# Two pre-norm transformer layers with causal and windowed attention over four sequences

A Trainium2 kernel in raw Bass, and a series of changes to it. Each change is traced through the code, then its result is given.

The kernel runs eight layer passes, two for each of four sequences: even passes use causal attention, odd passes use a windowed one, and each is followed by a gated feed-forward block with integer weights. TensorE multiplies into the three-slot `ring` and into `opsum`. ScalarE and VectorE evacuate these and, with GpSimd, split values into high and low parts and do normalisation, softmax and residual adds. TensorE, VectorE, ScalarE and GpSimd each walk the same list `plan.events` for a layer. Dependences between engines, and most within one, are carried by semaphores; within the layer passes their thresholds are running counts over all layers.

## The inputs

The reference program's inputs, by name, type and shape:

~~~text
L0_attn_a_x: float32 [4, 1024, 256]
L0_attn_a_W1: float32 [256, 768]
L0_attn_a_b1: float32 [768]
L0_attn_a_Wp: float32 [256, 256]
L0_attn_a_bp: float32 [256]
L0_attn_b_Wq: float32 [256, 256]
L0_attn_b_Wk: float32 [256, 256]
L0_attn_b_Wv: float32 [256, 256]
L0_attn_b_Wo: float32 [256, 256]
L0_attn_b_last_k_init: float32 [63, 16, 16]
L0_attn_b_last_v_init: float32 [63, 16, 16]
L0_ffn_w_gate: int32 [768, 256]
L0_ffn_w_up: int32 [768, 256]
L0_ffn_w_down: int32 [256, 768]
~~~

## The kernel

This version passes the check below. Parts that the changes do not touch are left out, as marked.

~~~python
from contextlib import ExitStack
import numpy as np
import concourse.bass as bass
from concourse import mybir
P = 128
B, S, E = 4, 1024, 256
HEADS, DH = 16, 16
GROUPS, HG = 4, 4
W = 64
HIDDEN = 768
NT = S // P
HALF = S // 2
KPAD = W + S + W
SP_ROWS = 6 * DH
MAX_ROWS = SP_ROWS + 2
Q_PART = (0, 1, 0, 1, 2, 0)
K_PART = (0, 0, 1, 1, 0, 2)
M_HID = HIDDEN // P
EPS = 1e-5
QSCALE = 0.25
DEQUANT = float(np.float32(1.0 / 127.0))
MASKED = -1.0e30
RING = 3
V_FIRST = 4
ALU = mybir.AluOpType
ACT = mybir.ActivationFunctionType
AX = mybir.AxisListType
# ... lines 28 to 31 left out
class Plan:
    def __init__(self, causal):
        self.causal = causal
        self.vt = NT if causal else NT + 1
# ... lines 36 to 49 left out
    def units(self, tile, width):
        per = 4 if width <= 256 else 2 if width <= 512 else 1
        return [(tile, h, per, 1024 // per) for h in range(0, HG, per)]
    def a_width(self, i):
        return P * (i + 1) if self.causal else P + W
    def queries(self, j):
        if self.causal:
            return P * j, S
        return max(0, P * j - W), min(S, P * j + P)
    def b_width(self, j):
        return self.queries(j)[1] - self.queries(j)[0]
# ... lines 61 to 180 left out
PLANS = (Plan(True), Plan(False)) * B
def running(counts):
    return [sum(counts[:n]) for n in range(len(counts) + 1)]
A_BASE = running([GROUPS * p.n_a for p in PLANS])
B_BASE = running([GROUPS * p.n_b for p in PLANS])
V_BASE = running([GROUPS * p.n_j for p in PLANS])
MASKED_BASE = running([GROUPS * p.n_j if p.causal else 0 for p in PLANS])
VT = (NT, NT + 1) * B
VT_BASE = running(VT)
LAYERS = 2 * B
COPIED, NORMED = 2 * GROUPS - 2, 2 * GROUPS
GU_SLOT = (0, 2, 0, 2, 1, 0, 2, 1, 0, 2, 1, 0)
def layers_kernel(nc, x, att_a, att_b, b_qk, b_v, wp_a, wp_b, b_p, w_gu, w_dn, k_init, v_init, out):
    img_qkv = [nc.dram_tensor(f"img_qkv{a}", [P, 3072], F32, kind="Internal").ap() for a in range(2)]
    img_wp = [nc.dram_tensor(f"img_wp{a}", [P, 1024], F32, kind="Internal").ap() for a in range(2)]
    img_gu = nc.dram_tensor("img_gu", [P, 6144], F32, kind="Internal").ap()
    ones_dram = nc.dram_tensor("ones_dram", [2, HEADS * KPAD], BF16, kind="Internal").ap()
    with ExitStack() as ctx:
        where = [16512]
        def region(size):
            at = where[0]
            where[0] += (size + 31) // 32 * 32
            assert where[0] <= nc.sbuf_usable_end, where[0]
            return at
        def at(name, address, shape, dt):
            return nc.alloc_sbuf_tensor_at(name, shape, dt, offset=address)
        def sb(name, shape, dt):
            n = int(np.prod(shape[1:])) * (2 if dt == BF16 else 4)
            return at(name, region(n), shape, dt)
        def sem(name):
            return ctx.enter_context(nc.semaphore(name))
        ring = ctx.enter_context(nc.psum_tensor("ring", [P, RING, 2, 512], F32))
        opsum = ctx.enter_context(nc.psum_tensor("opsum", [P, 2, 512], F32))
        X = sb("X", [P, NT, E], F32)
        r_xt = region(18432 + 12288)
        xt_hi = at("xt_hi", r_xt, [P, 2, KPAD], F32R)
        xt_lo = at("xt_lo", r_xt + 2 * KPAD * 4, [P, 2, KPAD], F32R)
        t32 = at("t32", r_xt + 18432, [P, 2, HALF], F32)
        rest = at("rest", r_xt + 18432 + 4096, [P, 4, HALF], F32)
        wp_sb = at("wp_sb", r_xt + 18432, [P, 2, 512], F32R)
        o_hi = at("o_hi", r_xt + 18432 + 8192, [P, 2, HALF], F32R)
        r_z = region(73728)
        q_st = at("q_st", r_z, [MAX_ROWS, HEADS, S], BF16)
        k_st = at("k_st", r_z + HEADS * S * 2, [MAX_ROWS, HEADS, KPAD], BF16)
# ... lines 225 to 240 left out
        V = sb("V", [P, NT + 1, HEADS, DH, 2], F32)
# ... lines 242 to 259 left out
        v_pre = sb("v_pre", [W, E], F32)
        k_pre = sb("k_pre", [P, 2, 3, W], BF16)
        stats = sb("stats", [P, NT, 6], F32)
        mv = sb("mv", [P, NT, 2], F32)
        std = sb("std", [P, NT], F32)
        rstd = sb("rstd", [P, NT], F32)
        sums = sb("sums", [P, 2, 16], F32)
        rsum = sb("rsum", [P, 2, 16], F32)
        table = sb("table", [P, 9], F32)
        second = sb("second", [P, 2], F32)
        wide = sb("wide", [1, 1], I32)
        k_raw = at("k_raw", r_p, [P, 2, W], F32)
        k_res = at("k_res", r_p + 1024, [P, 2, 2, W], F32)
# ... lines 273 to 285 left out
        s_dve = sem("dve_setup")
        s_ones = sem("ones_stored")
        arrived = sem("engines_arrived")
        go_on = {n: sem(f"go_on_{n}") for n in ("pool", "dve", "act", "pe")}
        out_stored = sem("out_stored")
        names = {}
        for n in ("x_in qkv_in wp_in gu_in ones_in kpads stats_done aggr_done std_done rstd_done xn_done "
                  "turned xhi_done xlo_done qk_ready qk_evac part_hi part_rest part_mid part_lo stack0 stack1 stack2 "
                  "v_ready v_done masked direct a_ready a_max t_ready peak_hi peak_done peak_rows "
                  "b_ready exp_done pv_done o_copied sums_out0 sums_out1 rsum_done rsum_back0 rsum_back1 "
                  "bcast_done on_f on_hi_done on_lo_done packed0 packed1 x_bias proj_ready res_done "
                  "gu_ready gate_done hid_done h_hi_done h_lo_done table_in").split():
            names[n] = sem(n)
        (x_in, qkv_in, wp_in, gu_in, ones_in, kpads, stats_done, aggr_done, std_done, rstd_done, xn_done,
         turned, xhi_done, xlo_done, qk_ready, qk_evac, part_hi, part_rest, part_mid, part_lo, stack0, stack1, stack2,
         v_ready, v_done, masked, direct, a_ready, a_max, t_ready, peak_hi, peak_done, peak_rows,
         b_ready, exp_done, pv_done, o_copied, sums_out0, sums_out1, rsum_done, rsum_back0, rsum_back1,
         bcast_done, on_f, on_hi_done, on_lo_done, packed0, packed1, x_bias, proj_ready, res_done,
         gu_ready, gate_done, hid_done, h_hi_done, h_lo_done, table_in) = names.values()
        stack_in = (stack0, stack1, stack2)
        sums_out = (sums_out0, sums_out1)
# ... lines 307 to 312 left out
        def set_up(eng, go):
            eng.sem_inc(arrived, 1)
            eng.wait_ge(go, 1)
            eng.sem_clear(go)
        def split_at(n):
            i, width = n % 2, weights[n][1]
            if n == 3:
                return (raw[n][:].rearrange("p (m c) -> p m c", m=M_HID),
                        w_dn_sb[:, :, 0:256], w_dn_sb[:, :, 256:512])
            return raw[n][:], st_hi[i][:, 0:width], st_lo[i][:, 0:width]
        def stored_before(n):
            return 64 * len([m for m in range(n % 2, n, 2) if m != 3])
        def flat(slot):
            return ring[:, slot, :, :].rearrange("p a c -> p (a c)")
        def heads_of(slot, unit, width):
            return flat(slot).rearrange("p (h c) -> p h c", c=unit[3])[:, 0:unit[2], 0:width]
        def part_of(n):
            heads, h, which = n // 4, n // 2 % 2, n % 2
            if which == 0:
                return q_part[:, heads, :, HALF * h:HALF * h + HALF]
            return k_part[:, heads, :, cols(h)]
        def proj_bank(t):
            return (ring[:, 2, 0, :], ring[:, 2, 1, :], opsum[:, 0, :])[t % 3]
        def normed(g):
            return osb if g == GROUPS - 1 else onf
        def cols(h):
            return slice(W + HALF * h, W + HALF * h + HALF)
        @block.gpsimd
        def _(pool):
# ... lines 342 to 366 left out
            for a in range(LAYERS):
                causal = a % 2 == 0
                for n in range(8):
                    pool.wait_ge(part_mid, 8 * a + n + 1)
                    part = part_of(n)
                    pool.tensor_tensor(part[:, 2, :], rest[:, n % 4, :], part[:, 1, :],
                                       ALU.subtract).then_inc(part_lo, 1)
                if causal:
                    pool.wait_ge(x_in, 8 * a + 16)
                    pool.wait_ge(out_stored, 16 * a)
                    pool.tensor_tensor(X[:], x_next[:], bias_p[:, None, :].to_broadcast([P, NT, E]),
                                       ALU.add).then_inc(x_bias, 1)
                    pool.wait_ge(x_bias, a + 1)
                    pool.memset(onf[:], 0.0).then_inc(x_bias, 1)
                plan = PLANS[a]
                for e in plan.events:
                    kind, g, k = e
                    if kind == "H":
                        pool.wait_ge(on_hi_done, NORMED * a + plan.nth[e] + 1)
                        o = normed(g)[:, k, :]
                        pool.tensor_tensor(o.bitcast(F32R), o, o_hi[:, k, :].bitcast(F32),
                                           ALU.subtract).then_inc(on_lo_done, 1)
                    elif causal and kind == "B" and k + 1 in plan.b_upto:
                        j = plan.b_units[k][0]
                        pool.wait_ge(exp_done, B_BASE[a] + g * plan.n_b + k + 1)
                        block = probs[:, (g * plan.n_j + j) % 2, :, 0:P]
                        pool.affine_select(out=block, in_=block, compare_op=ALU.is_ge, fill=0.0, base=0,
                                           pattern=[[0, HG], [1, P]],
                                           channel_multiplier=-1).then_inc(masked, 1)
                if causal:
                    pool.wait_ge(pv_done, V_BASE[a + 1])
                    pool.tensor_copy(k_part[:, :, :, 0:W], k_pre[:]).then_inc(kpads, 1)
                    pool.memset(k_part[:, :, :, W + S:], 0.0).then_inc(kpads, 1)
                for k in range(12):
                    n, m = divmod(k, M_HID)
                    pool.wait_ge(h_hi_done, 12 * a + k + 1)
                    c = slice(HALF * n, HALF * n + HALF)
                    pool.tensor_tensor(h_lo[:, m, c], hid[:, k % 2, :], h_hi[:, m, c].bitcast(F32),
                                       ALU.subtract).then_inc(h_lo_done, 1)
        @block.vector
        def _(dve):
            def stats_of(n, t):
                src = x_next if n % 4 == 3 else X
                if n % 4 < 3:
                    dve.wait_ge(res_done, NT * n + t + 1)
                dve.bn_stats(stats[:, t, :], src[:, t, :]).then_inc(stats_done, 1)
                dve.wait_ge(stats_done, NT * (n + 1) + t + 1)
                dve.bn_aggr(mv[:, t, :], stats[:, t, :]).then_inc(aggr_done, 1)
            def scale(n, h):
                src = x_next if n % 4 == 3 else X
                base = n + 1
                dve.wait_ge(std_done, 2 * base + h + 1)
                dve.reciprocal(rstd[:, 4 * h:4 * h + 4], std[:, 4 * h:4 * h + 4]).then_inc(rstd_done, 1)
                dve.wait_ge(rstd_done, 2 * base + h + 1)
                if 2 * base + h:
                    dve.wait_ge(turned, 2 * base + h)
                for t in range(4 * h, 4 * h + 4):
                    dve.tensor_scalar(xn[:, t % 4, :], src[:, t, :], mv[:, t, 0:1], rstd[:, t:t + 1],
                                      ALU.subtract, ALU.mult).then_inc(xn_done, 1)
            def second_part(h, base):
                dve.wait_ge(xhi_done, 2 * base + h + 1)
                dve.tensor_tensor(xt_lo[:, :, cols(h)], ring[:, h, :, :], xt_hi[:, :, cols(h)].bitcast(F32),
                                  ALU.subtract).then_inc(xlo_done, 1)
            def residual(n, t, psum):
                dve.wait_ge(proj_ready, NT * n + t + 1)
                dve.tensor_tensor(X[:, t, :], X[:, t, :], psum[:, 0:E], ALU.add).then_inc(res_done, 1)
            def parts(a, n):
                dve.wait_ge(part_hi, 8 * a + n + 1)
                if n >= 4:
                    dve.wait_ge(part_lo, 8 * a + n - 3)
                part = part_of(n)
                dve.tensor_tensor(rest[:, n % 4, :], t32[:, n % 2, :], part[:, 0, :],
                                  ALU.subtract).then_inc(part_rest, 1)
                dve.wait_ge(part_rest, 8 * a + n + 1)
                dve.tensor_copy(part[:, 1, :], rest[:, n % 4, :]).then_inc(part_mid, 1)
            def attention(a):
                plan = PLANS[a]
                for e in plan.events:
                    kind, g, k = e
                    if kind == "Q":
                        if not plan.causal and (g, k) == (0, 1):
                            second_part(1, 2 * a)
                        for which in range(2):
                            parts(a, 4 * g + 2 * k + which)
                    elif kind == "A":
                        i, h, heads, _ = unit = plan.a_units[k]
                        dve.wait_ge(a_ready, A_BASE[a] + g * plan.n_a + k + 1)
                        dve.tensor_reduce(peak[:, g % 2, :].rearrange("p (h i) -> p h i", i=NT)[:, h:h + heads, i],
                                          heads_of(plan.slot[e], unit, plan.a_width(i)),
                                          AX.X, ALU.max).then_inc(a_max, 1)
                    elif kind == "T":
                        n = 4 * a + g
                        dve.wait_ge(t_ready, n + 1)
                        if n:
                            dve.wait_ge(peak_rows, 32 * n)
                        src = ring[0:32, plan.slot[e], 0, 0:P]
                        dve.tensor_scalar(peak_b[:, 0, :], src, -1.0, None, ALU.mult).then_inc(peak_hi, 1)
                        dve.wait_ge(peak_hi, n + 1)
                        dve.scalar_tensor_tensor(out=peak_b[:, 1, :], in0=src, scalar=-1.0,
                                                 in1=peak_b[:, 0, :], op0=ALU.mult,
                                                 op1=ALU.subtract).then_inc(peak_done, 1)
                    elif kind == "R":
                        dve.wait_ge(sums_out[k], 16 * ((GROUPS - 1) * a + g + 1))
                        dve.reciprocal(rsum[:, k, :], sums[:, k, :]).then_inc(rsum_done, 1)
                    elif kind == "M":
                        dve.wait_ge(rsum_back[k], 16 * ((GROUPS - 1) * a + g + 1))
                        dve.stream_shuffle(onf[:, k, :], onf[:, k, :], [0] * 32).then_inc(bcast_done, 1)
                        dve.wait_ge(bcast_done, NORMED * a + plan.nth[e] + 1)
                        dve.tensor_tensor(onf[:, k, :], osb[:, k, :], onf[:, k, :], ALU.mult).then_inc(on_f, 1)
                    elif kind == "D":
                        dve.wait_ge(pv_done, V_BASE[a] + plan.n_j * g + plan.last[k] + 1)
                        dve.wait_ge(on_f, NORMED * a + plan.nth["M", g - 1, k] + 1)
                        dve.stream_shuffle(osb[:, k, :], opsum[:, k, :], [1] * 32).then_inc(bcast_done, 1)
                        dve.wait_ge(bcast_done, NORMED * a + plan.nth[e] + 1)
                        dve.reciprocal(osb[:, k, :], osb[:, k, :]).then_inc(direct, 1)
                        dve.wait_ge(direct, 2 * a + k + 1)
                        dve.tensor_tensor(osb[:, k, :], opsum[:, k, :], osb[:, k, :], ALU.mult).then_inc(on_f, 1)
                    elif kind == "O":
                        if plan.causal and k == 0:
                            dve.wait_ge(x_bias, a + 1)
                        residual(2 * a, k, proj_bank(k))
                        stats_of(2 * a, k)
                scale(2 * a, 0)
                for t in range(4, NT):
                    residual(2 * a, t, proj_bank(t))
                    stats_of(2 * a, t)
                    if t == 5:
                        second_part(0, 2 * a + 1)
                scale(2 * a, 1)
            def ffn(a):
                n = 2 * a + 1
                for k in range(12):
                    dve.wait_ge(gate_done, 12 * a + k + 1)
                    if k >= 2:
                        dve.wait_ge(h_lo_done, 12 * a + k - 1)
                    dve.scalar_tensor_tensor(out=hid[:, k % 2, :], in0=ring[:, GU_SLOT[k], 1, :],
                                             scalar=DEQUANT * DEQUANT, in1=gate[:, k % 2, :],
                                             op0=ALU.mult, op1=ALU.mult).then_inc(hid_done, 1)
                    if k == 1:
                        second_part(1, 2 * a + 1)
                    if k >= 9:
                        residual(n, k - 9, opsum[:, (k - 9) % 2, :])
                        if a % 2 == 0:
                            stats_of(n, k - 9)
                    if a in next_x and k >= 8:
                        if k == 8:
                            dve.wait_ge(x_in, 8 * a + 24)
                        stats_of(n, 2 * (k - 8))
                        stats_of(n, 2 * (k - 8) + 1)
                residual(n, 3, opsum[:, 1, :])
                if a % 2 == 0:
                    stats_of(n, 3)
                    scale(n, 0)
                    residual(n, 4, opsum[:, 0, :])
                    stats_of(n, 4)
                    second_part(0, n + 1)
                    for t in range(5, NT):
                        residual(n, t, opsum[:, t % 2, :])
                        stats_of(n, t)
                    scale(n, 1)
                elif a in next_x:
                    scale(n, 0)
                    residual(n, 4, opsum[:, 0, :])
                    second_part(0, n + 1)
                    scale(n, 1)
                    residual(n, 5, opsum[:, 1, :])
                    second_part(1, n + 1)
                    for t in range(6, NT):
                        residual(n, t, opsum[:, t % 2, :])
                else:
                    for t in range(4, NT):
                        residual(n, t, opsum[:, t % 2, :])
            def stats_first():
                dve.wait_ge(x_in, 16)
                for t in range(NT):
                    dve.bn_stats(stats[:, t, :], x_next[:, t, :]).then_inc(stats_done, 1)
                    dve.wait_ge(stats_done, t + 1)
                    dve.bn_aggr(mv[:, t, :], stats[:, t, :]).then_inc(aggr_done, 1)
            stats_first()
            for n, (_, _, ints) in enumerate(weights):
                dve.wait_ge(s_raw[n], 16)
                if ints:
                    dve.tensor_copy(raw[n][:], raw_i[n][:]).then_inc(s_split, 1)
                else:
                    dve.engine_nop().then_inc(s_split, 1)
                src, hi, lo = split_at(n)
                dve.wait_ge(s_first, n + 1)
                if n >= 2:
                    dve.wait_ge(s_img[n % 2], stored_before(n))
                    dve.wait_ge(s_wide, 1)
                dve.tensor_tensor(lo, src, hi.bitcast(F32), ALU.subtract).then_inc(s_split, 1)
                if n == 0:
                    scale(-1, 0)
                    dve.wait_ge(s_small, 16 * 6)
                    dve.tensor_copy(bv_all[:], bv_col[:, :, None].to_broadcast([P, 2, P])).then_inc(s_bias, 1)
                elif n == 1:
                    second_part(0, 0)
# ... lines 564 to 571 left out
            dve.wait_ge(s_wide, 4)
            dve.tensor_scalar(wide[:], second[0:1, 1:2], 0.0, None, ALU.is_gt).then_inc(s_wide, 1)
            dve.wait_ge(s_wide, 5)
            dve.wait_ge(s_pool, 15)
            dve.tensor_copy(ident_b[:], ident[:]).then_inc(s_split, 1)
            dve.tensor_copy(mask_a[0][:], mask_f[:, 0, 0:P]).then_inc(s_split, 1)
            dve.tensor_copy(mask_a[1][:], mask_f[:, 1, :]).then_inc(s_split, 1)
            dve.tensor_copy(mask_b[:], mask_f[:, 2, :]).then_inc(s_split, 1)
            for m in range(4):
                dve.tensor_scalar(bias_q4[:, m:m + 1], bias_qk[:, m:m + 1], (QSCALE, 1.0)[m % 2], None,
                                  ALU.mult).then_inc(s_split, 1)
            done = 2 * len(weights) + 8
            dve.tensor_copy(k_pre[:, :, 0, :], k_raw[:]).then_inc(s_split, 1)
            for n in range(2):
                dve.wait_ge(s_split, done + 1)
                src = k_raw[:] if n == 0 else k_res[:, :, 0, :]
                dve.tensor_tensor(k_res[:, :, n, :], src, k_pre[:, :, n, :], ALU.subtract).then_inc(s_split, 1)
                dve.wait_ge(s_split, done + 2)
                dve.tensor_copy(k_pre[:, :, n + 1, :], k_res[:, :, n, :]).then_inc(s_split, 1)
                done += 2
            dve.wait_ge(s_split, done + 1)
            dve.wait_ge(s_bias, 2)
            dve.tensor_tensor(bias_p[:], bias_p[:], ring[:, 2, 0, 0:E], ALU.add).then_inc(s_bias, 1)
            dve.wait_ge(s_bias, 3)
            for i in range(2):
# ... lines 597 to 604 left out
        def _(act):
            def first_of_weights(n):
                act.wait_ge(s_raw[n], 16)
                act.wait_ge(s_split, 2 * n + 1)
                if n >= 2:
                    act.wait_ge(s_img[n % 2], stored_before(n))
                src, hi, _ = split_at(n)
                act.activation(hi, src, ACT.Copy).then_inc(s_first, 1)
            def root(h, base):
                act.wait_ge(aggr_done, NT * base + 4 * h + 4)
                act.activation(std[:, 4 * h:4 * h + 4], mv[:, 4 * h:4 * h + 4, 1], ACT.Sqrt,
                               bias=EPS).then_inc(std_done, 1)
            def first_of_turned(h, base):
                act.wait_ge(turned, 2 * base + h + 1)
                act.activation(xt_hi[:, :, cols(h)], ring[:, h, :, :], ACT.Copy).then_inc(xhi_done, 1)
            def load_table(function, n):
                act.activation(table[:, n % 8:n % 8 + 1], table[:, 8:9], function).then_inc(table_in, 1)
            def value(a, t):
                act.wait_ge(v_ready, VT_BASE[a] + t + 1)
                rows = slice(W if a % 2 and t == 0 else 0, P)
                if a % 2 and t == 0:
                    act.activation(V[0:W, 0, :, :, 0], v_pre[:].rearrange("p (h d) -> p h d", d=DH),
                                   ACT.Copy).then_inc(v_done, 1)
                act.activation(V[rows, t, :, :, 0],
                               opsum[rows, t % 2, 0:E].rearrange("p (h d) -> p h d", d=DH),
                               ACT.Copy).then_inc(v_done, 1)
            def attention(a):
                plan = PLANS[a]
                for e in plan.events:
                    kind, g, k = e
                    if kind == "P":
                        value(a, k)
                    elif kind == "Q":
                        for which in range(2):
                            n = 8 * a + 4 * g + 2 * k + which
                            m = 2 * g + which
                            act.wait_ge(qk_ready, n + 1)
                            if n >= 2:
                                act.wait_ge(part_rest, n - 1)
                                act.wait_ge(part_hi, n - 1)
                            act.activation(t32[:, n % 2, :], ring[:, plan.slot[e], which, :], ACT.Identity,
                                           bias=bias_q4[:, m:m + 1] if plan.causal else 0.0,
                                           scale=(QSCALE, 1.0)[which]).then_inc(qk_evac, 1)
                            act.wait_ge(qk_evac, n + 1)
                            act.activation(part_of(n - 8 * a)[:, 0, :], t32[:, n % 2, :],
                                           ACT.Copy).then_inc(part_hi, 1)
                        if not plan.causal and (g, k) == (0, 0):
                            first_of_turned(1, 2 * a)
                        if (g, k) == (1, 1):
                            load_table(ACT.Exp, 4 * a)
                    elif kind == "B":
                        jt, h, heads, _ = unit = plan.b_units[k]
                        j = g * plan.n_j + jt
                        if k == 0 and g == 0:
                            for s in stack_in:
                                act.wait_ge(s, 192 * (a + 1))
                        act.wait_ge(b_ready, B_BASE[a] + g * plan.n_b + k + 1)
                        if j >= 2:
                            act.wait_ge(pv_done, V_BASE[a] + j - 1)
                        w = plan.b_width(jt)
                        act.activation(probs[:, j % 2, h:h + heads, 0:w], heads_of(plan.slot[e], unit, w),
                                       ACT.Exp).then_inc(exp_done, 1)
                    elif kind == "C":
                        act.wait_ge(pv_done, V_BASE[a] + plan.n_j * g + plan.last[k] + 1)
                        if g:
                            act.wait_ge(on_f, NORMED * a + plan.nth["M", g - 1, k] + 1)
                        elif plan.causal:
                            act.wait_ge(x_bias, a + 2)
                        else:
                            act.wait_ge(packed[k], 128 * a)
                        act.activation(osb[:, k, :], opsum[:, k, :], ACT.Copy).then_inc(o_copied, 1)
                    elif kind == "H":
                        mult = ("D" if g == GROUPS - 1 else "M", g, k)
                        act.wait_ge(on_f, NORMED * a + plan.nth[mult] + 1)
                        if 4 * a + g:
                            act.wait_ge(packed[k], 32 * (4 * a + g))
                        act.activation(o_hi[:, k, :], normed(g)[:, k, :], ACT.Copy).then_inc(on_hi_done, 1)
                load_table(ACT.Sqrt, 4 * a + 1)
                root(0, 2 * a + 1)
                first_of_turned(0, 2 * a + 1)
                root(1, 2 * a + 1)
                load_table(ACT.Silu, 4 * a + 2)
            def ffn(a):
                n = 2 * a + 1
                def first_part(k):
                    n, m = divmod(k, M_HID)
                    act.wait_ge(hid_done, 12 * a + k + 1)
                    act.activation(h_hi[:, m, HALF * n:HALF * n + HALF], hid[:, k % 2, :],
                                   ACT.Copy).then_inc(h_hi_done, 1)
                for k in range(12):
                    if k == 2:
                        first_of_turned(1, 2 * a + 1)
                    act.wait_ge(gu_ready, 12 * a + k + 1)
                    if k >= 2:
                        act.wait_ge(hid_done, 12 * a + k - 1)
                    act.activation(gate[:, k % 2, :], ring[:, GU_SLOT[k], 0, :], ACT.Silu,
                                   scale=DEQUANT).then_inc(gate_done, 1)
                    if k:
                        first_part(k - 1)
                first_part(11)
                if a % 2 == 0 or a in next_x:
                    load_table(ACT.Sqrt, 4 * a + 3)
                    root(0, n + 1)
                    first_of_turned(0, n + 1)
                    root(1, n + 1)
                if a in next_x:
                    first_of_turned(1, n + 1)
            root(0, 0)
            root(1, 0)
            for n in range(len(weights)):
                first_of_weights(n)
                if n in (0, 1):
                    first_of_turned(n, 0)
            set_up(act, go_on["act"])
            for a in range(LAYERS):
# ... lines 720 to 722 left out
        def _(pe):
            def turn(h, base):
                for tt in range(4):
                    pe.wait_ge(xn_done, NT * base + 4 * h + tt + 1)
                    for k in range(2):
                        last = pe.transpose(ring[:, h, k, P * tt:P * tt + P], xn[:, tt, P * k:P * k + P],
                                            ident[:])
                last.then_inc(turned, 1)
            def qk(a, e):
                _, p, n = e
                pe.wait_ge(xlo_done, 4 * a + n + 1)
                for which in range(2):
                    m = 2 * p + which
                    dst = ring[:, PLANS[a].slot[e], which, :]
                    for k in range(2):
# ... lines 738 to 741 left out
                        last = pe.matmul(dst, lo, xt_hi[:, k, cols(n)], start=False, stop=(k == 1))
                    last.then_inc(qk_ready, 1)
            def value(a, t):
                c = P * t + (0 if a % 2 else W)
                if t == 0:
                    pe.wait_ge(res_done, 2 * NT * a)
                if t >= 2:
                    pe.wait_ge(v_done, VT_BASE[a] + (a + 1) // 2 + t - 1)
                dst = opsum[:, t % 2, 0:E]
                for k in range(2):
                    wv = w_qkv[:, 2048 + 512 * k:2048 + 512 * k + 512]
                    pe.matmul(dst, xt_hi[:, k, c:c + P], wv[:, 0:E], start=(k == 0), stop=False)
                    pe.matmul(dst, xt_hi[:, k, c:c + P], wv[:, E:2 * E], start=False, stop=False)
                    last = pe.matmul(dst, xt_lo[:, k, c:c + P], wv[:, 0:E], start=False, stop=(k == 1))
                last.then_inc(v_ready, 1)
            def project(a, t):
                if t % 4 == 0:
                    pe.wait_ge(packed[t // 4], 128 * (a + 1))
                if t == 0:
                    pe.wait_ge(wp_in, 16 * (a + 1))
                if t >= 3:
                    pe.wait_ge(res_done, 2 * NT * a + t - 2)
                dst = proj_bank(t)[:, 0:E]
                for k in range(2):
                    hi, lo = on_hi[:, k, P * t:P * t + P], on_lo[:, k, P * t:P * t + P]
                    pe.matmul(dst, hi, wp_sb[:, k, 0:E], start=(k == 0), stop=False)
                    pe.matmul(dst, hi, wp_sb[:, k, E:2 * E], start=False, stop=False)
                    last = pe.matmul(dst, lo, wp_sb[:, k, 0:E], start=False, stop=(k == 1))
                last.then_inc(proj_ready, 1)
            def attention(a):
                plan = PLANS[a]
                pe.wait_ge(qkv_in, 16 * (a + 1))
                released = {"A": (a_max, A_BASE[a], plan.n_a), "B": (exp_done, B_BASE[a], plan.n_b),
                            "T": (peak_done, 4 * a, 1)}
                def slot_free(e):
                    if plan.before[e]:
                        kind, g, k = plan.before[e]
                        if kind == "Q":
                            pe.wait_ge(qk_evac, 8 * a + 4 * g + 2 * k + 2)
                        else:
                            s, base, per = released[kind]
                            pe.wait_ge(s, base + g * per + k + 1)
                def masks(slot, unit, width, mask):
                    _, _, heads, per = unit
                    w = mask.shape[-1]
                    together = 2 if per == 256 else 1
                    for n in range(0, heads, together):
                        dst = flat(slot)[:, per * n:per * (n + together)]
                        dst = dst.rearrange("p (h c) -> p h c", h=together)[:, :, width - w:width]
                        last = pe.matmul(dst, ident_b[:], mask[:, None, :].to_broadcast([P, together, w]),
                                         start=False, stop=True, skip_group_check=True)
                    return last
                for e in plan.events:
# ... lines 795 to 804 left out
                    elif kind == "A":
# ... lines 806 to 815 left out
                        for n in range(heads):
                            q = q_st[0:SP_ROWS, HG * g + h0 + n, P * i:P * i + P]
                            for c in range(0, w, 512):
                                d = min(512, w - c)
                                pe.matmul(flat(plan.slot[e])[:, per * n + c:per * n + c + d], q,
                                          k_st[0:SP_ROWS, HG * g + h0 + n, first_key + c:first_key + c + d],
                                          start=(per * n % 512 == 0), stop=False, skip_group_check=True)
                        masks(plan.slot[e], unit, w, mask_a[a % 2][:]).then_inc(a_ready, 1)
                    elif kind == "T":
                        slot_free(e)
# ... lines 826 to 828 left out
                    elif kind == "B":
                        if k == 0:
                            pe.wait_ge(peak_rows, 32 * (4 * a + g + 1))
                            if g == 0:
                                pe.wait_ge(ones_in, 16 * (a + 1))
                        slot_free(e)
                        j, h0, heads, per = unit = plan.b_units[k]
                        q0, q1 = plan.queries(j)
                        w = q1 - q0
                        first_key = P * j + (W if plan.causal else 0)
                        for n in range(heads):
                            kk = k_st[:, HG * g + h0 + n, first_key:first_key + P]
                            for c in range(0, w, 512):
                                d = min(512, w - c)
                                last = pe.matmul(flat(plan.slot[e])[:, per * n + c:per * n + c + d], kk,
                                                 q_st[:, HG * g + h0 + n, q0 + c:q0 + c + d],
                                                 start=(per * n % 512 == 0), stop=plan.causal,
                                                 skip_group_check=True)
                        if not plan.causal:
                            first = q0 - (P * j - W)
                            last = masks(plan.slot[e], unit, w, mask_b[:, first:first + w])
                        last.then_inc(b_ready, 1)
                    elif kind == "V":
                        jj = g * plan.n_j + k
                        if plan.causal:
                            pe.wait_ge(masked, MASKED_BASE[a] + jj + 1)
                        else:
                            pe.wait_ge(exp_done, B_BASE[a] + g * plan.n_b + plan.b_upto[k])
                        if k == 0 and g == 0:
                            pe.wait_ge(v_done, VT_BASE[a] + (a + 1) // 2 + VT[a])
                        q0, q1 = plan.queries(k)
                        for bank in range(2):
                            c0, c1 = max(q0, 512 * bank), min(q1, 512 * bank + 512)
                            if c0 >= c1:
                                continue
                            opens, closes = k == plan.opens[bank], k == plan.last[bank]
# ... lines 865 to 871 left out
                        last.then_inc(pv_done, 1)
                    elif kind == "O":
                        project(a, k)
                for t in range(4, NT):
                    project(a, t)
                    if t == 5:
                        turn(0, 2 * a + 1)
            def ffn(a, wide_weights):
                n = 2 * a + 1
                def gate_up(k):
                    h, m = divmod(k, M_HID)
                    pe.wait_ge(xlo_done, 4 * a + h + 3)
                    before = [n for n in range(k) if GU_SLOT[n] == GU_SLOT[k]]
                    if before:
                        pe.wait_ge(hid_done, 12 * a + before[-1] + 1)
                    elif GU_SLOT[k] == 2:
                        pe.wait_ge(res_done, 2 * NT * a + NT)
                    elif GU_SLOT[k] == 1:
                        pe.wait_ge(xlo_done, 4 * a + 4)
                    for u in range(2):
                        dst = ring[:, GU_SLOT[k], u, :]
                        f = HIDDEN * u + P * m
                        for kk in range(2):
                            hi, lo = w_gu_sb[:, 0, kk, f:f + P], w_gu_sb[:, 1, kk, f:f + P]
                            pe.matmul(dst, hi, xt_hi[:, kk, cols(h)], start=(kk == 0), stop=False)
                            last = pe.matmul(dst, hi, xt_lo[:, kk, cols(h)], start=False,
                                             stop=(kk == 1 and not wide_weights))
                            if wide_weights:
                                last = pe.matmul(dst, lo, xt_hi[:, kk, cols(h)], start=False, stop=(kk == 1))
                    last.then_inc(gu_ready, 1)
                def down(t):
                    pe.wait_ge(h_lo_done, 12 * a + M_HID * (t // 4 + 1))
                    if t >= 2:
                        pe.wait_ge(res_done, NT * n + t - 1)
                    dst = opsum[:, t % 2, 0:E]
                    for m in range(M_HID):
                        hi, lo = h_hi[:, m, P * t:P * t + P], h_lo[:, m, P * t:P * t + P]
                        pe.matmul(dst, hi, w_dn_sb[:, m, 0:E], start=(m == 0), stop=False)
                        if wide_weights:
                            pe.matmul(dst, hi, w_dn_sb[:, m, E:2 * E], start=False, stop=False)
                        last = pe.matmul(dst, lo, w_dn_sb[:, m, 0:E], start=False, stop=(m == M_HID - 1))
                    last.then_inc(proj_ready, 1)
                pe.wait_ge(gu_in, 32 * (a + 1))
                for k in range(12):
                    gate_up(k)
                    if k == 1:
                        turn(1, 2 * a + 1)
                    if k >= 9:
                        down(k - 9)
                down(3)
                for t in range(4, NT):
                    down(t)
                    if t == 4 and (a % 2 == 0 or a in next_x):
                        pe.wait_ge(hid_done, 12 * a + 12)
                        turn(0, n + 1)
                    if t == 5 and a in next_x:
                        turn(1, n + 1)
            pe.wait_ge(s_pool, 3)
            for h in range(2):
                turn(h, 0)
            pe.wait_ge(s_split, 2)
            for k in range(4 * HIDDEN // P):
                lo = st_lo[0][:, P * k:P * k + P]
# ... lines 935 to 962 left out
            def load(n):
                src, _, ints = weights[n]
                sp.dma_start((raw_i if ints else raw)[n][:], src).then_inc(s_raw[n], 16)
# ... lines 966 to 1001 left out
            def load_qkv(a):
                sp.dma_start(w_qkv[:].bitcast(F32), img_qkv[a]).then_inc(qkv_in, 16)
# ... lines 1004 to 1090 left out
def kernel(L0_attn_a_x, L0_attn_a_W1, L0_attn_a_b1, L0_attn_a_Wp, L0_attn_a_bp, L0_attn_b_Wq, L0_attn_b_Wk,
# ... lines 1092 to 1095 left out
    def halves(w):
        w = np.asarray(w).reshape(-1, 2, 8, DH).transpose(0, 1, 3, 2)
        return w.reshape(w.shape[0], 2, P)
    def rows(w):
        w = np.asarray(w)
        return np.ascontiguousarray(w.reshape(-1, P, w.shape[1]).transpose(1, 0, 2).reshape(P, -1))
    def qkv(q, k, v):
        q, k = halves(q), halves(k)
        qk = np.stack([q, k], axis=2).reshape(q.shape[0], 4 * P)
        return rows(np.concatenate([qk, np.asarray(v)], axis=1))
# ... lines 1106 to 1129 left out
    for name, a in data.items():
        a = np.ascontiguousarray(a)
        arrays[f"in_{name}"] = a
        args.append(nc.dram_tensor(f"in_{name}", a.shape, mybir.dt.from_np(a.dtype), kind="ExternalInput").ap())
    args.append(nc.dram_tensor("y", (B, S, E), F32, kind="ExternalOutput").ap())
# ... lines 1135 to 1138 left out
~~~

## The check

Each version is built for the chip and then run in the instruction-level simulator with its race detector on. The run must end, and the outputs must be finite and agree with the reference within bounds. A version can fail by a data race (a PSUM bank conflict among them), a semaphore race, a deadlock, NaN or inf, wrong values, a read of memory that it has not written, or a refusal by the build. The simulator fills memory that was never written with NaN and refuses most reads of bytes that still belong to an earlier tile.

## Change 1, to the kernel above

~~~diff
--- before.py
+++ after.py
@@ -415,9 +415,21 @@
             def scale(n, h):
                 src = x_next if n % 4 == 3 else X
                 base = n + 1
-                dve.wait_ge(std_done, 2 * base + h + 1)
-                dve.reciprocal(rstd[:, 4 * h:4 * h + 4], std[:, 4 * h:4 * h + 4]).then_inc(rstd_done, 1)
-                dve.wait_ge(rstd_done, 2 * base + h + 1)
+                c = slice(4 * h, 4 * h + 4)
+                at = 5 * (2 * base + h)
+                dve.wait_ge(aggr_done, NT * base + 4 * h + 4)
+                dve.tensor_scalar(rstd[:, c], mv[:, c, 1], EPS, None, ALU.add).then_inc(rstd_done, 1)
+                dve.wait_ge(rstd_done, at + 1)
+                dve.scalar_tensor_tensor(out=std[:, c], in0=mv[:, c, 1], scalar=EPS, in1=rstd[:, c],
+                                         op0=ALU.add, op1=ALU.mult).then_inc(rstd_done, 1)
+                dve.wait_ge(rstd_done, at + 2)
+                dve.scalar_tensor_tensor(out=std[:, c], in0=std[:, c], scalar=-0.5, in1=rstd[:, c],
+                                         op0=ALU.mult, op1=ALU.mult).then_inc(rstd_done, 1)
+                dve.wait_ge(rstd_done, at + 3)
+                dve.tensor_scalar(std[:, c], std[:, c], 1.5, None, ALU.add).then_inc(rstd_done, 1)
+                dve.wait_ge(rstd_done, at + 4)
+                dve.tensor_tensor(rstd[:, c], rstd[:, c], std[:, c], ALU.mult).then_inc(rstd_done, 1)
+                dve.wait_ge(rstd_done, at + 5)
                 if 2 * base + h:
                     dve.wait_ge(turned, 2 * base + h)
                 for t in range(4 * h, 4 * h + 4):
~~~

The change computes `rstd` in `scale` with five VectorE instructions on `mv`, using `std` as scratch, in place of a reciprocal of ScalarE's square root, and leaves `root` as it was. Two things are to be checked: whether every access to `std` by `scale` is ordered against the write by `root`, and whether the five instructions give 1/sqrt(variance + `EPS`) over the variances that occur.

`root(0, 1)` on ScalarE waits for `aggr_done` 8 * 1 + 4 = 12 and writes `std[:, 0:4]`. `scale(0, 0)` on VectorE has base 1, so `at` is 10. It waits for the same `aggr_done` 12, raised by VectorE's own `stats_of(0, 3)`, then for `rstd_done` 11, also its own, and its second instruction writes `std[:, c]`, the same four columns. Both waits are on counts that VectorE raises, so neither says that `root` has finished. The removed wait on `std_done` was the one that did.

At base 0 VectorE passes `dve.wait_ge(s_first, n + 1)` first, and ScalarE raises `s_first` behind both roots in its FIFO queue. At base 1 the twelfth `aggr_done` releases both writers at once.

With u = variance + `EPS`, the instructions give u(1.5 - 0.5u³). This is one refinement from the guess u, accurate only near u = 1: at u = 4 it gives -122 for 0.5. That second fault shows only in values; the unordered writes to `std` exist in layer 0 whatever the variances are.

Verdict: it fails with a data race.

Result: the version failed with a data race.

~~~text
RaceCondition: Single-core race (core 0)
WRITE(std_101) without proper synchronization with prior op WRITE(std_101) which is Activation instruction #139, but this WRITE is only synchronized with Activation instructions through #136.
Prior Instruction I-4749 : ACT Activation wait:S[aggr_done]>=12 out=[dt.float32@std_101_set:[[8, 128], [1, 4]]] in=[dt.float32@mv_100_set+1:[[16, 128], [2, 4]], 0.00001, 1, 0] func=ActivationFunctionType.Sqrt  update:S[std_done]++1
[cut]
~~~

## Change 2, to the kernel above

~~~diff
--- before.py
+++ after.py
@@ -17,6 +17,7 @@
 K_PART = (0, 0, 1, 1, 0, 2)
 M_HID = HIDDEN // P
 EPS = 1e-5
+ROOT_GUESS = float(0x5F3759DF)
 QSCALE = 0.25
 DEQUANT = float(np.float32(1.0 / 127.0))
 MASKED = -1.0e30
@@ -263,6 +264,7 @@
         mv = sb("mv", [P, NT, 2], F32)
         std = sb("std", [P, NT], F32)
         rstd = sb("rstd", [P, NT], F32)
+        half_var = sb("half_var", [P, NT], F32)
         sums = sb("sums", [P, 2, 16], F32)
         rsum = sb("rsum", [P, 2, 16], F32)
         table = sb("table", [P, 9], F32)
@@ -289,14 +291,14 @@
         go_on = {n: sem(f"go_on_{n}") for n in ("pool", "dve", "act", "pe")}
         out_stored = sem("out_stored")
         names = {}
-        for n in ("x_in qkv_in wp_in gu_in ones_in kpads stats_done aggr_done std_done rstd_done xn_done "
+        for n in ("x_in qkv_in wp_in gu_in ones_in kpads stats_done aggr_done rstd_done xn_done "
                   "turned xhi_done xlo_done qk_ready qk_evac part_hi part_rest part_mid part_lo stack0 stack1 stack2 "
                   "v_ready v_done masked direct a_ready a_max t_ready peak_hi peak_done peak_rows "
                   "b_ready exp_done pv_done o_copied sums_out0 sums_out1 rsum_done rsum_back0 rsum_back1 "
                   "bcast_done on_f on_hi_done on_lo_done packed0 packed1 x_bias proj_ready res_done "
                   "gu_ready gate_done hid_done h_hi_done h_lo_done table_in").split():
             names[n] = sem(n)
-        (x_in, qkv_in, wp_in, gu_in, ones_in, kpads, stats_done, aggr_done, std_done, rstd_done, xn_done,
+        (x_in, qkv_in, wp_in, gu_in, ones_in, kpads, stats_done, aggr_done, rstd_done, xn_done,
          turned, xhi_done, xlo_done, qk_ready, qk_evac, part_hi, part_rest, part_mid, part_lo, stack0, stack1, stack2,
          v_ready, v_done, masked, direct, a_ready, a_max, t_ready, peak_hi, peak_done, peak_rows,
          b_ready, exp_done, pv_done, o_copied, sums_out0, sums_out1, rsum_done, rsum_back0, rsum_back1,
@@ -415,9 +417,27 @@
             def scale(n, h):
                 src = x_next if n % 4 == 3 else X
                 base = n + 1
-                dve.wait_ge(std_done, 2 * base + h + 1)
-                dve.reciprocal(rstd[:, 4 * h:4 * h + 4], std[:, 4 * h:4 * h + 4]).then_inc(rstd_done, 1)
-                dve.wait_ge(rstd_done, 2 * base + h + 1)
+                c = slice(4 * h, 4 * h + 4)
+                y, t, v = rstd[:, c], std[:, c], mv[:, c, 1]
+                at = 13 * (2 * base + h)
+                dve.wait_ge(aggr_done, NT * base + 4 * h + 4)
+                dve.tensor_scalar(t, v, EPS, None, ALU.add).then_inc(rstd_done, 1)
+                dve.tensor_scalar(half_var[:, c], v, EPS, -0.5, ALU.add, ALU.mult).then_inc(rstd_done, 1)
+                dve.wait_ge(rstd_done, at + 2)
+                dve.tensor_scalar(y.bitcast(I32), t.bitcast(I32), 1, None,
+                                  ALU.arith_shift_right).then_inc(rstd_done, 1)
+                dve.wait_ge(rstd_done, at + 3)
+                dve.tensor_scalar(y.bitcast(I32), y.bitcast(I32), -1.0, ROOT_GUESS, ALU.mult,
+                                  ALU.add).then_inc(rstd_done, 1)
+                for n in range(3):
+                    dve.wait_ge(rstd_done, at + 4 + 3 * n)
+                    dve.tensor_tensor(t, y, y, ALU.mult).then_inc(rstd_done, 1)
+                    dve.wait_ge(rstd_done, at + 5 + 3 * n)
+                    dve.tensor_tensor(t, t, half_var[:, c], ALU.mult).then_inc(rstd_done, 1)
+                    dve.wait_ge(rstd_done, at + 6 + 3 * n)
+                    dve.scalar_tensor_tensor(out=y, in0=t, scalar=1.5, in1=y, op0=ALU.add,
+                                             op1=ALU.mult).then_inc(rstd_done, 1)
+                dve.wait_ge(rstd_done, at + 13)
                 if 2 * base + h:
                     dve.wait_ge(turned, 2 * base + h)
                 for t in range(4 * h, 4 * h + 4):
@@ -610,10 +630,6 @@
                     act.wait_ge(s_img[n % 2], stored_before(n))
                 src, hi, _ = split_at(n)
                 act.activation(hi, src, ACT.Copy).then_inc(s_first, 1)
-            def root(h, base):
-                act.wait_ge(aggr_done, NT * base + 4 * h + 4)
-                act.activation(std[:, 4 * h:4 * h + 4], mv[:, 4 * h:4 * h + 4, 1], ACT.Sqrt,
-                               bias=EPS).then_inc(std_done, 1)
             def first_of_turned(h, base):
                 act.wait_ge(turned, 2 * base + h + 1)
                 act.activation(xt_hi[:, :, cols(h)], ring[:, h, :, :], ACT.Copy).then_inc(xhi_done, 1)
@@ -651,7 +667,7 @@
                         if not plan.causal and (g, k) == (0, 0):
                             first_of_turned(1, 2 * a)
                         if (g, k) == (1, 1):
-                            load_table(ACT.Exp, 4 * a)
+                            load_table(ACT.Exp, 2 * a)
                     elif kind == "B":
                         jt, h, heads, _ = unit = plan.b_units[k]
                         j = g * plan.n_j + jt
@@ -679,11 +695,8 @@
                         if 4 * a + g:
                             act.wait_ge(packed[k], 32 * (4 * a + g))
                         act.activation(o_hi[:, k, :], normed(g)[:, k, :], ACT.Copy).then_inc(on_hi_done, 1)
-                load_table(ACT.Sqrt, 4 * a + 1)
-                root(0, 2 * a + 1)
+                load_table(ACT.Silu, 2 * a + 1)
                 first_of_turned(0, 2 * a + 1)
-                root(1, 2 * a + 1)
-                load_table(ACT.Silu, 4 * a + 2)
             def ffn(a):
                 n = 2 * a + 1
                 def first_part(k):
@@ -703,14 +716,9 @@
                         first_part(k - 1)
                 first_part(11)
                 if a % 2 == 0 or a in next_x:
-                    load_table(ACT.Sqrt, 4 * a + 3)
-                    root(0, n + 1)
                     first_of_turned(0, n + 1)
-                    root(1, n + 1)
                 if a in next_x:
                     first_of_turned(1, n + 1)
-            root(0, 0)
-            root(1, 0)
             for n in range(len(weights)):
                 first_of_weights(n)
                 if n in (0, 1):
~~~

The change replaces ScalarE's `root` and the VectorE reciprocal with an integer-seeded reciprocal square root and three refinement steps on VectorE, and drops `std_done` and the Sqrt table loads. Two things are to be checked: whether the `I32` views of `std` and `rstd` yield a seed that three steps bring within bounds, and whether each `rstd_done` threshold matches the increments made by then.

The shift takes the bits of variance + `EPS`, a positive float, and halves them as an integer. The next instruction, times -1.0 plus `ROOT_GUESS`, is arithmetic, and the Trainium skill's "VectorE: DVE Perf Modes" says that VectorE computes in fp32, with integers exact only below 2^24. Near 2^30 fp32 steps are 64 or 128, so the seed is off by under 200 mantissa units, about 2.4e-5, against the method's own 3.5e-2. `half_var` is -0.5 times the variance + `EPS`, so each trip forms y(1.5 - 0.5uy²) and turns an error e into about 1.5e²: 1.8e-3, 5e-6, then fp32 rounding. This holds for any positive variance.

One call makes 2 + 1 + 1 + 3 * 3 = 13 increments, and `at` is 13 times the number of earlier calls. The shift waits for 2, the seed for 3, trip 0 for 4, 5, 6, trip 2 for 10, 11, 12, and `xn` for 13: each is every increment issued so far. `src` and `base` are taken before the loop rebinds `n`. The `aggr_done` wait covers `mv`, and `std` has VectorE as its one user.

Verdict: it passes the check.

Result: the version passed the check.

## Change 3, to the kernel above

~~~diff
--- before.py
+++ after.py
@@ -835,27 +835,27 @@
                         j, h0, heads, per = unit = plan.b_units[k]
                         q0, q1 = plan.queries(j)
                         w = q1 - q0
-                        first_key = P * j + (W if plan.causal else 0)
+                        first_key = P * j + (W if a == 0 else 0)
                         for n in range(heads):
                             kk = k_st[:, HG * g + h0 + n, first_key:first_key + P]
                             for c in range(0, w, 512):
                                 d = min(512, w - c)
                                 last = pe.matmul(flat(plan.slot[e])[:, per * n + c:per * n + c + d], kk,
                                                  q_st[:, HG * g + h0 + n, q0 + c:q0 + c + d],
-                                                 start=(per * n % 512 == 0), stop=plan.causal,
+                                                 start=(per * n % 512 == 0), stop=(a == 0),
                                                  skip_group_check=True)
-                        if not plan.causal:
+                        if a == 1:
                             first = q0 - (P * j - W)
                             last = masks(plan.slot[e], unit, w, mask_b[:, first:first + w])
                         last.then_inc(b_ready, 1)
                     elif kind == "V":
                         jj = g * plan.n_j + k
-                        if plan.causal:
-                            pe.wait_ge(masked, MASKED_BASE[a] + jj + 1)
+                        if a == 0:
+                            pe.wait_ge(masked, jj + 1)
                         else:
                             pe.wait_ge(exp_done, B_BASE[a] + g * plan.n_b + plan.b_upto[k])
                         if k == 0 and g == 0:
-                            pe.wait_ge(v_done, VT_BASE[a] + (a + 1) // 2 + VT[a])
+                            pe.wait_ge(v_done, VT_BASE[a] + a + VT[a])
                         q0, q1 = plan.queries(k)
                         for bank in range(2):
                             c0, c1 = max(q0, 512 * bank), min(q1, 512 * bank + 512)
@@ -875,19 +875,19 @@
                 for t in range(4, NT):
                     project(a, t)
                     if t == 5:
-                        turn(0, 2 * a + 1)
+                        turn(0, 2 * a)
             def ffn(a, wide_weights):
                 n = 2 * a + 1
                 def gate_up(k):
                     h, m = divmod(k, M_HID)
-                    pe.wait_ge(xlo_done, 4 * a + h + 3)
+                    pe.wait_ge(xlo_done, 4 * a + h + 1)
                     before = [n for n in range(k) if GU_SLOT[n] == GU_SLOT[k]]
                     if before:
                         pe.wait_ge(hid_done, 12 * a + before[-1] + 1)
                     elif GU_SLOT[k] == 2:
                         pe.wait_ge(res_done, 2 * NT * a + NT)
                     elif GU_SLOT[k] == 1:
-                        pe.wait_ge(xlo_done, 4 * a + 4)
+                        pe.wait_ge(xlo_done, 4 * a + 2)
                     for u in range(2):
                         dst = ring[:, GU_SLOT[k], u, :]
                         f = HIDDEN * u + P * m
~~~

The change rewrites several TensorE conditions and counts in terms of `a` being 0 or 1, and lowers the base passed to `turn` and the `xlo_done` thresholds. Two things are to be checked: whether the tests on `a` select the same keys, masks and waits as `plan.causal` for every layer, and whether `turn(0, 2 * a)` and `gate_up` wait for the `xn` and `xt_lo` they read.

`PLANS = (Plan(True), Plan(False)) * B` makes every even layer of eight causal. At a = 0 and a = 1 the new tests choose the same branches, `MASKED_BASE[0]` is 0 and (a + 1) // 2 equals a. From layer 2 they differ: keys start at the wrong offset, and `v_done` is awaited at 17 + 2 + 8 = 27 where `value` has raised 8 + 10 + 8 = 26. That fault lies two layers on.

In layer 0, `turn(0, 0)` now follows `project(a, 5)`. It waits for `xn_done` 1 to 4, but TensorE's two setup turns already waited for counts up to 8, so these waits pass at once. `project(a, 5)` needs only `res_done` 3, so TensorE can be reading `xn[:, 0:4, :]` while VectorE runs `scale(0, 0)`. That call writes the same four tiles once `turned` is 2, and the setup turns alone reach 2. Write and read are unordered: a data race on `xn`.

`gate_up(0)` likewise asks for `xlo_done` 1, a count `qk` already needed, but it stands behind this turn in TensorE's program.

Verdict: it fails with a data race.

Result: the version failed with a data race.

~~~text
RaceCondition: Single-core race (core 0)
WRITE(xn_70) without proper synchronization with prior op READ(xn_70) which is PE instruction #880, but this WRITE is only synchronized with PE instructions through #867.
Prior Instruction I-8231 :  PE Matmult wait:S[xn_done]>=1 out=[dt.float32@ring_set:[[3072, 128], [1, 128]]] in=[dt.float32@ident_87_set:[[128, 128], [1, 128]], dt.float32@xn_70_set:[[1024, 128], [1, 128]]] start_tensor_calc=True stop_tensor_calc=True is_transpose=True tile_size=(128, 128) tile_position=(0, 0) 
[cut]
~~~

## Change 4, to the kernel above

~~~diff
--- before.py
+++ after.py
@@ -215,7 +215,6 @@
         r_xt = region(18432 + 12288)
         xt_hi = at("xt_hi", r_xt, [P, 2, KPAD], F32R)
         xt_lo = at("xt_lo", r_xt + 2 * KPAD * 4, [P, 2, KPAD], F32R)
-        t32 = at("t32", r_xt + 18432, [P, 2, HALF], F32)
         rest = at("rest", r_xt + 18432 + 4096, [P, 4, HALF], F32)
         wp_sb = at("wp_sb", r_xt + 18432, [P, 2, 512], F32R)
         o_hi = at("o_hi", r_xt + 18432 + 8192, [P, 2, HALF], F32R)
@@ -290,14 +289,14 @@
         out_stored = sem("out_stored")
         names = {}
         for n in ("x_in qkv_in wp_in gu_in ones_in kpads stats_done aggr_done std_done rstd_done xn_done "
-                  "turned xhi_done xlo_done qk_ready qk_evac part_hi part_rest part_mid part_lo stack0 stack1 stack2 "
+                  "turned xhi_done xlo_done qk_ready part_hi part_rest part_mid part_lo stack0 stack1 stack2 "
                   "v_ready v_done masked direct a_ready a_max t_ready peak_hi peak_done peak_rows "
                   "b_ready exp_done pv_done o_copied sums_out0 sums_out1 rsum_done rsum_back0 rsum_back1 "
                   "bcast_done on_f on_hi_done on_lo_done packed0 packed1 x_bias proj_ready res_done "
                   "gu_ready gate_done hid_done h_hi_done h_lo_done table_in").split():
             names[n] = sem(n)
         (x_in, qkv_in, wp_in, gu_in, ones_in, kpads, stats_done, aggr_done, std_done, rstd_done, xn_done,
-         turned, xhi_done, xlo_done, qk_ready, qk_evac, part_hi, part_rest, part_mid, part_lo, stack0, stack1, stack2,
+         turned, xhi_done, xlo_done, qk_ready, part_hi, part_rest, part_mid, part_lo, stack0, stack1, stack2,
          v_ready, v_done, masked, direct, a_ready, a_max, t_ready, peak_hi, peak_done, peak_rows,
          b_ready, exp_done, pv_done, o_copied, sums_out0, sums_out1, rsum_done, rsum_back0, rsum_back1,
          bcast_done, on_f, on_hi_done, on_lo_done, packed0, packed1, x_bias, proj_ready, res_done,
@@ -431,14 +430,18 @@
                 dve.wait_ge(proj_ready, NT * n + t + 1)
                 dve.tensor_tensor(X[:, t, :], X[:, t, :], psum[:, 0:E], ALU.add).then_inc(res_done, 1)
             def parts(a, n):
+                heads, half, which = n // 4, n // 2 % 2, n % 2
+                src = ring[:, PLANS[a].slot["Q", heads, half], which, :]
                 dve.wait_ge(part_hi, 8 * a + n + 1)
                 if n >= 4:
                     dve.wait_ge(part_lo, 8 * a + n - 3)
-                part = part_of(n)
-                dve.tensor_tensor(rest[:, n % 4, :], t32[:, n % 2, :], part[:, 0, :],
-                                  ALU.subtract).then_inc(part_rest, 1)
-                dve.wait_ge(part_rest, 8 * a + n + 1)
-                dve.tensor_copy(part[:, 1, :], rest[:, n % 4, :]).then_inc(part_mid, 1)
+                hi = part_of(n)[:, 0, :]
+                if PLANS[a].causal:
+                    m = 2 * heads + which
+                    dve.scalar_tensor_tensor(out=rest[:, n % 4, :], in0=src, scalar=bias_q4[:, m:m + 1], in1=hi,
+                                             op0=ALU.add, op1=ALU.subtract).then_inc(part_rest, 1)
+                else:
+                    dve.tensor_tensor(rest[:, n % 4, :], src, hi, ALU.subtract).then_inc(part_rest, 1)
             def attention(a):
                 plan = PLANS[a]
                 for e in plan.events:
@@ -547,6 +550,9 @@
                 dve.wait_ge(s_raw[n], 16)
                 if ints:
                     dve.tensor_copy(raw[n][:], raw_i[n][:]).then_inc(s_split, 1)
+                elif n in (1, 2):
+                    queries = raw[n][:].rearrange("p (k m c) -> p k m c", k=2, c=P)[:, :, 0:4:2, :]
+                    dve.tensor_scalar(queries, queries, QSCALE, None, ALU.mult).then_inc(s_split, 1)
                 else:
                     dve.engine_nop().then_inc(s_split, 1)
                 src, hi, lo = split_at(n)
@@ -636,18 +642,15 @@
                         value(a, k)
                     elif kind == "Q":
                         for which in range(2):
-                            n = 8 * a + 4 * g + 2 * k + which
+                            n = 4 * g + 2 * k + which
                             m = 2 * g + which
-                            act.wait_ge(qk_ready, n + 1)
-                            if n >= 2:
-                                act.wait_ge(part_rest, n - 1)
-                                act.wait_ge(part_hi, n - 1)
-                            act.activation(t32[:, n % 2, :], ring[:, plan.slot[e], which, :], ACT.Identity,
-                                           bias=bias_q4[:, m:m + 1] if plan.causal else 0.0,
-                                           scale=(QSCALE, 1.0)[which]).then_inc(qk_evac, 1)
-                            act.wait_ge(qk_evac, n + 1)
-                            act.activation(part_of(n - 8 * a)[:, 0, :], t32[:, n % 2, :],
-                                           ACT.Copy).then_inc(part_hi, 1)
+                            act.wait_ge(qk_ready, 8 * a + n + 1)
+                            act.activation(part_of(n)[:, 0, :], ring[:, plan.slot[e], which, :], ACT.Identity,
+                                           bias=bias_q4[:, m:m + 1] if plan.causal else 0.0).then_inc(part_hi, 1)
+                        for which in range(2):
+                            n = 4 * g + 2 * k + which
+                            act.wait_ge(part_rest, 8 * a + n + 1)
+                            act.activation(part_of(n)[:, 1, :], rest[:, n % 4, :], ACT.Copy).then_inc(part_mid, 1)
                         if not plan.causal and (g, k) == (0, 0):
                             first_of_turned(1, 2 * a)
                         if (g, k) == (1, 1):
@@ -777,7 +780,7 @@
                     if plan.before[e]:
                         kind, g, k = plan.before[e]
                         if kind == "Q":
-                            pe.wait_ge(qk_evac, 8 * a + 4 * g + 2 * k + 2)
+                            pe.wait_ge(part_rest, 8 * a + 4 * g + 2 * k + 2)
                         else:
                             s, base, per = released[kind]
                             pe.wait_ge(s, base + g * per + k + 1)
~~~

The change removes `t32` and `qk_evac`, scales the query weights at setup, reads `ring` directly for the first part and the remainder, and moves the second part to ScalarE. Two things are to be checked: whether waiting on `part_rest` in `slot_free` protects `ring` until both engines have read it, and whether the waits on `part_hi`, `part_rest`, `part_mid` and `part_lo` form no cycle.

`slot_free` asks for `part_rest` 8 * a + 4 * g + 2 * k + 2, which VectorE raises with the subtraction for `which` = 1, its second read of the slot. Before each subtraction `parts` waits for `part_hi` 8 * a + n + 1, which ScalarE raises on finishing its read of that bank. The count thus means both engines have read both banks. `which` selects a 512-float bank, so VectorE enters a bank only after ScalarE has left it, as the Trainium skill's "PSUM — Partial Sum Buffer" demands. `QSCALE` enters once, through `raw`: the activation has no scale, `bias_q4` is already scaled, and VectorE repeats the same sum before subtracting.

ScalarE raises both `part_hi` counts of an entry before it first waits for `part_rest`. VectorE's subtraction for n needs that `part_hi` and, from n = 4, `part_lo` 8 * a + n - 3. The latter is GpSimd's work for n - 4, which needs `part_mid` from ScalarE two `Q` entries earlier. Every wait points backwards, so no circle closes. That `part_lo` also shows that ScalarE and GpSimd have finished with `rest[:, n % 4, :]` before it is overwritten. For n below 4 of a later layer, the `gate_done` and `h_lo_done` that VectorE awaited in the previous `ffn` show the same, because ScalarE and GpSimd raise them behind their work on `rest`.

Verdict: it passes the check.

Result: the version passed the check.
